# A change to a kernel

A Trainium2 kernel in raw Bass. Each change is traced through the code before it is run; then its result is given, and at the end why.

## The inputs

From the reference program:

~~~python
kernel_name = 'mk_lm_tower_d2_tok_ids256_r4_c89d5e'
~~~

The reference program's inputs, by name, type and shape:

~~~text
x: int32 [128, 128]
L0_tok_embed_table: float32 [25000, 150]
L0_tok_W1: float32 [75, 64]
L0_tok_b1: float32 [64]
L0_tok_W2: float32 [75, 64]
L0_tok_b2: float32 [64]
L0_tok_Wa: float32 [64, 1]
L0_tok_ba: float32 [1]
L0_attn_Wq: float32 [64, 64]
L0_attn_bq: float32 [64]
L0_attn_Wk: float32 [64, 64]
L0_attn_bk: float32 [64]
L0_attn_Wv: float32 [64, 64]
L0_attn_bv: float32 [64]
L0_attn_Wo: float32 [64, 64]
L0_attn_bo: float32 [64]
L0_ffn_ln1_w: float32 [64]
L0_ffn_ln2_w: float32 [64]
L0_ffn_wq: float32 [64, 64]
L0_ffn_wk: float32 [32, 64]
L0_ffn_wv: float32 [32, 64]
L0_ffn_wo: float32 [64, 64]
L0_ffn_router_w: float32 [8, 64]
L0_ffn_w1: float32 [8, 170, 64]
L0_ffn_w2: float32 [8, 64, 170]
L0_ffn_w3: float32 [8, 170, 64]
L1_attn_conv_w: float32 [64, 64, 5]
L1_attn_conv_b: float32 [64]
L1_attn_sqrt_beta: float32 [1, 1, 64]
L1_attn_ln_w: float32 [64]
L1_attn_ln_b: float32 [64]
L1_attn_q_w: float32 [64, 64]
L1_attn_q_b: float32 [64]
L1_attn_k_w: float32 [64, 64]
L1_attn_k_b: float32 [64]
L1_attn_v_w: float32 [64, 64]
L1_attn_v_b: float32 [64]
L1_attn_out_w: float32 [64, 64]
L1_attn_out_b: float32 [64]
L1_attn_gammas: float32 [8, 1, 1]
L1_ffn_attention_mask: float32 [8, 1, 1, 1024]
L1_ffn_wr: float32 [64, 1]
L1_ffn_br: float32 [1]
L1_ffn_w1: float32 [64, 256]
L1_ffn_b1: float32 [256]
L1_ffn_w2: float32 [256, 64]
L1_ffn_b2: float32 [64]
~~~

## The kernel

This version passes the check below. Parts that the changes do not touch are left out, as marked.

~~~python
from contextlib import ExitStack
import concourse.bass as bass
import numpy as np
from concourse import mybir
ALU = mybir.AluOpType
ACT = mybir.ActivationFunctionType
AX = mybir.AxisListType.X
F32 = mybir.dt.float32
BF16 = mybir.dt.bfloat16
I32 = mybir.dt.int32
P = 128
D = 64
GB = 4
W = GB * P
TILE = 2 * P
ROW = 2 * D + 2
BLANK = 13 * ROW
# ... lines 18 to 66 left out
def phase_embed_attend(nc, dram, H, ident, gathered, NB):
# ... lines 68 to 71 left out
    SLOTS = 4
# ... lines 73 to 76 left out
    with ExitStack() as ctx:
# ... lines 78 to 95 left out
        part = [m.sb(f"part{u}", [P, 2, GB, D]) for u in range(SLOTS)]
# ... lines 97 to 140 left out
        with nc.Block() as block:
# ... lines 142 to 317 left out
            def _(dve):
# ... lines 319 to 326 left out
                def body(unit):
# ... lines 328 to 380 left out
                    if on:
                        dve.wait_ge(S["gate_exp"], S.now(n))
                        nc.vector.tensor_scalar(gate[u][:], gate[u][:], 1.0, None, ALU.add).then_inc(S["gate_plus"], 1)
                        dve.wait_ge(S["gate_plus"], S.now(n))
                        nc.vector.reciprocal(gate[u][:], gate[u][:]).then_inc(S["gated"], 1)
                        dve.wait_ge(S["gated"], S.now(n))
                        for k in range(2):
                            nc.vector.tensor_tensor(part[u][:, k], grouped(b_part[k][:, 0:GB * KX], KX)[:, :, 0:D],
                                                    over(gate[u][:, k, :], D), ALU.mult)\
                                .then_inc(S["part1"] if k else S["part0"], 1)
                        dve.wait_ge(S["part1"], S.now(n))
                        dve.wait_ge(S["bias_added"], S.past(n))
                        nc.vector.tensor_tensor(h0[u][:], part[u][:, 0], part[u][:, 1], ALU.add)\
                            .then_inc(S["h0_made"], 1)
                        dve.wait_ge(S["h0_made"], S.now(n))
                        for b in range(GB):
                            done = nc.vector.bn_stats(st[u][:, b, :], h0[u][:, b, :])
                        done.then_inc(S["stats"], 1)
                        dve.wait_ge(S["stats"], S.now(n))
                        dve.wait_ge(S["rstd_made"], S.past(n))
                        dve.sem_inc(passed, 1)
                        for b in range(GB):
                            done = nc.vector.bn_aggr(mv[u][:, b, :], st[u][:, b, :])
                        done.then_inc(S["moments"], 1)
                pipeline(dve, body)
        m.clear_semaphores()
def phase_block_attention(nc, dram, H, rows, logits, slot, pair, sent, ident, NB):
    NH, HD, NKV = 4, 16, 2
    NE = dram["router"].shape[1]
    STRIP = P // NH
    NG = NB // GB
    NQ = 2 * NG
    HALF = W // 2
    KEPT = 6
    PT = 8
# ... lines 416 to 427 stand in the diff
        wv = m_.sb("f_wv", [P, NKV * HD])
        wo = m_.sb("f_wo", [P, D])
        ln1, ln2 = m_.sb("f_ln1", [P, 1]), m_.sb("f_ln2", [P, 1])
        router = m_.sb("f_router", [P, NE])
        rope_q, cos_k, sin_k = [m_.sb(name, [P, P]) for name in ("rope_q", "cos_k", "sin_k")]
        hide_f = m_.sb("hide_f", [P, P])
        hide, ident_b = m_.sb("hide", [P, P], BF16), m_.sb("ident_b", [P, P], BF16)
        mean = m_.sb("b_mean", [P, GB])
        hc = [m_.sb(f"b_hc{u}", [P, GB, D]) for u in range(2)]
        sq, sq2 = m_.sb("b_sq", [P, GB, D]), m_.sb("b_sq2", [P, GB, D])
        ss, rstd = m_.sb("b_ss", [P, GB]), m_.sb("b_rstd", [P, GB])
        rsq, msq, rms = m_.sb("b_rsq", [P, GB]), m_.sb("b_msq", [P, GB]), m_.sb("b_rms", [P, GB])
        x = [m_.sb(f"b_x{u}", [P, GB, D]) for u in range(KEPT)]
        xn = m_.sb("b_xn", [P, GB, D])
        xT = [m_.sb(f"b_xT{u}", [P, HALF]) for u in range(2)]
        q = [m_.sb(f"b_q{u}", [P, W]) for u in range(2)]
        k0 = [m_.sb(f"b_k0{u}", [P, W]) for u in range(2)]
        k1 = m_.sb("b_k1", [P, W])
        v = [m_.sb(f"b_v{u}", [P, GB, NKV, STRIP]) for u in range(2)]
        mx = [m_.sb(f"b_mx{u}", [P, 2, GB]) for u in range(2)]
        pr = [m_.sb(f"b_pr{u}", [P, 2, W]) for u in range(2)]
        pT = [m_.sb(f"b_pT{u}", [P, W]) for u in range(PT)]
        attT = m_.sb("b_attT", [P, W])
        inv = m_.sb("b_inv", [P, GB, NH])
        y, yT = m_.sb("b_y", [P, GB, D]), m_.sb("b_yT", [P, HALF])
        x2 = [m_.sb(f"b_x2{u}", [P, GB, D]) for u in range(2)]
        ss2 = m_.sb("b_ss2", [P, GB])
        flT = m_.sb("b_flT", [P, W])
        blank = m_.sb("b_blank", [P, BLANK])
        rank, lane = m_.sb("rank", [P, NE]), m_.sb("e_place", [P, 1])
        earlier, all_ones = m_.sb("e_earlier", [P, P]), m_.sb("e_ones", [P, P])
        ex, tie, pick, both, first = [m_.sb(f"r_{name}", [P, LONGEST, NE]) for name in ("ex", "tie", "pick", "both", "first")]
        top, total, slot_f = [m_.sb(f"r_{name}", [P, LONGEST]) for name in ("top", "total", "slot_f")]
        hot, upto, later_page = [m_.sb(f"r_{name}", [P, NP * LONGEST]) for name in ("hot", "upto", "later_page")]
        resets = m_.sb("r_resets", [P, NP * LONGEST])
        mine, seen, pages, more_pages, fresh, ends = [m_.sb(f"r_{name}", [P, NP]) for name in
                                                      ("mine", "seen", "pages", "more_pages", "fresh", "ends")]
        at_last, at_fresh, edge, shift, opened = [m_.sb(f"r_{name}", [P, NP]) for name in
                                                  ("at_last", "at_fresh", "edge", "shift", "opened")]
        next_page, page_pair, found, free = [m_.sb(f"r_{name}", [P, 1]) for name in
                                             ("next_page", "page_pair", "found", "free")]
        past, spread_pair = m_.sb("r_past", [P, NP]), m_.sb("r_spread_pair", [P, P])
        counts = m_.sb("r_counts", [P, 2 * NP])
        bS = m_.ps("b_S", [P, 2, 512])
        bT, bO = m_.ps("b_T", [P, 512]), m_.ps("b_O", [P, 512])
        XA, XB = m_.ps("b_XA", [P, 2, 512]), m_.ps("b_XB", [P, 2, 512])
        loaded, ready = m_.sem("b_loaded"), m_.sem("b_ready")
        blanked, cleared = m_.sem("b_blanked"), m_.sem("b_cleared")
        route, seen_max, likely = m_.sem("r_route"), m_.sem("r_seen_max"), m_.sem("r_likely")
        counted, summed, taken, slotted = [m_.sem(f"r_{name}") for name in ("counted", "summed", "taken", "slotted")]
        diagonal, pair_spread, scattered = m_.sem("r_diagonal"), m_.sem("r_pair_spread"), m_.sem("r_scattered")
        cells = sent.shape[0] // P * sent.shape[1]
        assert cells % BLANK == 0
        U = {name: m_.sem(f"b_{name}") for name in
             ("scored", "max_made", "shifted", "exped", "turned", "pT_kept")}
        G = {name: m_.sem(f"bg_{name}") for name in
             ("summed", "mean_made", "centred", "squared", "spread", "log_var", "rstd_made", "x_made", "rstd_sq",
              "msq_made", "log_msq", "rms_made", "xn_made", "x_turned", "xT_kept", "q_made", "q_kept", "k0_made",
              "k0_kept", "k1_made", "k1_kept", "k_made", "v_made", "v_kept", "attended", "attT_kept", "back",
              "inv_sum", "y_made", "y_turned", "yT_kept", "out_made", "x2_made", "h_made", "squared2", "spread2",
              "log_ss", "rms2_made", "flat_half", "flat_made", "flat_turned", "flT_kept", "routed",
              "logits_kept")}
        LOADS, READY = 12 + 8 + 3, 14 + 1
        FIRST, LAST = -7, NQ + 8
# ... lines 492 to 502 stand in the diff
                eng.wait_ge(G[name], min(n, NG - 1) + 1)
        def cols(b):
            return slice(b * P, (b + 1) * P)
        def place(b):
            return b % 2, slice(b // 2 * P, (b // 2 + 1) * P)
        def halves(bank, width):
            return bank[:, :, 0:width]
        def natural(tile):
            return tile.rearrange("p (i h) d -> p h i d", h=2)
        with nc.Block() as block:
            @block.sync
            def _(sp):
                for dst, name in ((wq, "f_wq"), (wk, "f_wk"), (wkp, "f_wkp"), (wv, "f_wv"), (wo, "f_wo"),
                                  (ln1, "f_ln1"), (ln2, "f_ln2"), (router, "router")):
                    for half in range(2):
                        sp.dma_start(dst[half * D:(half + 1) * D, :], dram[name]).then_inc(loaded, 16)
                for dst, name in ((rope_q, "rope_q"), (cos_k, "cos_k"), (sin_k, "sin_k"), (hide_f, "hide"),
                                  (rank, "rank"), (earlier, "earlier"), (lane, "place")):
                    sp.dma_start(dst[:], dram[name]).then_inc(loaded, 16)
                sp.wait_ge(blanked, 1)
                by_part = sent.rearrange("(p r) c -> p (r c)", p=P)
                for k in range(cells // BLANK):
                    sp.dma_start(by_part[:, k * BLANK:(k + 1) * BLANK], blank[:]).then_inc(cleared, 16)
                sp.wait_ge(scattered, 16 * NB)
# ... lines 527 to 541 stand in the diff
                    m, j = K // 2, K % 2
                    for k in range(3):
                        if done < NB and ready_at[batch_of[done]] <= K:
                            send(batch_of[done], done)
                            done += 1
                    if j == 0:
                        n = m + 3
                        if there(n):
                            pool.wait_ge(G["summed"], n + 1)
                            pool.tensor_scalar(mean[:], mean[:], 1.0 / D, None, ALU.mult).then_inc(G["mean_made"], 1)
                            pool.wait_ge(G["mean_made"], n + 1)
                            pool.tensor_tensor(hc[n % 2][:], H[:, n * GB:(n + 1) * GB, :], over(mean[:], D),
                                               ALU.subtract).then_inc(G["centred"], 1)
                        n = m + 2
                        if there(n):
                            pool.wait_ge(G["rms_made"], n + 1)
                            pool.wait_ge(G["x_made"], n + 1)
                            after(pool, "x_turned", n - 1)
                            pool.tensor_tensor(xn[:], x[n % KEPT][:], over(rms[:], D), ALU.mult)\
                                .then_inc(G["xn_made"], 1)
                        n = m - 3
                        if there(n):
                            pool.wait_ge(G["x2_made"], n + 1)
                            hs = H[:, n * GB:(n + 1) * GB, :]
                            pool.tensor_tensor(hs, hs, x2[n % 2][:], ALU.add).then_inc(G["h_made"], 1)
                    else:
                        n = m - 3
                        if there(n):
                            pool.wait_ge(G["rms2_made"], n + 1)
                            for half in range(2):
                                pool.tensor_tensor(rows[:, n * GB:(n + 1) * GB, half * D:(half + 1) * D],
                                                   x2[n % 2][:], over(ss2[:], D), ALU.mult)\
                                    .then_inc(G["flat_made" if half else "flat_half"], 1)
                        n = m + 1
# ... lines 576 to 587 left out
            @block.tensor
            def _(pe):
                pe.wait_ge(ready, READY)
                def scores(K):
                    m, j = K // 2, K % 2
                    s = m % 2
                    if j == 0:
                        pe.wait_ge(G["q_kept"], m + 1)
                        pe.wait_ge(G["k_made"], m + 1)
                    if K >= 1:
                        pe.wait_ge(U["shifted"], K)
                    for e in range(2):
                        nc.tensor.matmul(bS[:, e, :], ident_b[:], hide[:, None, :].to_broadcast([P, GB, P]),
                                         start=True, stop=False)
                    for b in range(GB):
                        half, c = place(b)
                        c = slice(half * HALF + c.start, half * HALF + c.stop)
                        for e in range(2):
                            r = slice(STRIP * (2 * j + e), STRIP * (2 * j + e + 1))
                            last = nc.tensor.matmul(bS[:, e, cols(b)], q[s][r, c], k0[s][r, c], start=False,
                                                    stop=(b == GB - 1))
                    last.then_inc(U["scored"], 1)
                def turn(K, e):
                    w = 2 * K + e
                    pe.wait_ge(U["exped"], K + 1)
                    if w >= 1:
                        pe.wait_ge(U["pT_kept"], w)
                    if K % 2 and e == 0:
                        after(pe, "y_made", K // 2 - 1)
                    for b in range(GB):
                        last = nc.tensor.transpose(bT[:, cols(b)], pr[K % 2][:, e, cols(b)], ident[:])
                    last.then_inc(U["turned"], 1)
                def values(n):
                    pe.wait_ge(U["pT_kept"], NH * (n + 1))
# ... lines 622 to 628 stand in the diff
                        for h in range(NH):
                            last = nc.tensor.matmul(bO[STRIP * h:STRIP * (h + 1), cols(b)],
                                                    v[n % 2][:, 2 * half + b // 2, h * NKV // NH, :],
                                                    pT[(NH * n + h) % PT][:, cols(b)], start=True, stop=True)
                    last.then_inc(G["attended"], 1)
                def project(bank, weight, n, made):
                    for half in range(2):
                        r = slice(half * D, (half + 1) * D)
                        last = nc.tensor.matmul(bank[:, half, 0:HALF], weight[r, :], xT[n % 2][r, :],
                                                start=True, stop=True)
                    last.then_inc(G[made], 1)
                def by_token(bank, rows, weight, width, made):
                    for i in range(GB // 2):
                        for half in range(2):
                            r = slice(half * D, (half + 1) * D)
                            last = nc.tensor.matmul(bank[:, half, i * width:(i + 1) * width],
                                                    rows[r, i * P:(i + 1) * P], weight[r, :], start=True, stop=True)
                    last.then_inc(G[made], 1)
                def turn_pairs(bank, tile, made):
                    for i in range(GB // 2):
                        last = nc.tensor.transpose(bank[:, 0, cols(i)],
                                                   tile[:, 2 * i:2 * i + 2, :].rearrange("p b d -> p (b d)"), ident[:])
                    last.then_inc(G[made], 1)
                def count(r):
                    pe.wait_ge(counted, r + 1)
                    nc.tensor.matmul(bO[:, 0:NP], earlier[:], mine[:], start=True, stop=True)
                    nc.tensor.matmul(bO[:, NP:2 * NP], all_ones[:], mine[:], start=True, stop=True)\
                        .then_inc(summed, 1)
# ... lines 657 to 663 stand in the diff
                        scores(K)
                    if j == 0:
                        if 0 <= K - 1 < NQ:
                            turn(K - 1, 0)
                        if there(m - 2):
                            pe.wait_ge(G["y_made"], m - 1)
                            after(pe, "q_kept", m + 1)
                            after(pe, "flT_kept", m - 4)
                            after(pe, "yT_kept", m - 3)
                            turn_pairs(XB, y, "y_turned")
                        if 0 <= K - 1 < NQ:
                            turn(K - 1, 1)
                        if there(m - 4):
                            pe.wait_ge(G["flT_kept"], m - 3)
                            after(pe, "yT_kept", m - 2)
                            for b in range(GB):
                                half, _ = place(b)
                                r = slice(half * D, (half + 1) * D)
                                last = nc.tensor.matmul(XB[:, half, b // 2 * NE:(b // 2 + 1) * NE], flT[r, cols(b)],
                                                        router[r, :], start=True, stop=True)
                            last.then_inc(G["routed"], 1)
                        if there(m + 1):
                            pe.wait_ge(G["xT_kept"], m + 2)
                            after(pe, "x2_made", m - 3)
                            after(pe, "v_kept", m)
                            project(XA, wk, m + 1, "k0_made")
                            after(pe, "q_kept", m + 1)
                            after(pe, "yT_kept", m - 2)
                            after(pe, "logits_kept", m - 4)
                            project(XB, wkp, m + 1, "k1_made")
                    else:
                        if there(m - 1):
                            values(m - 1)
# ... lines 697 to 737 left out
                count(BATCHES - 1)
# ... lines 739 to 742 left out
            def _(act):
                act.preload_act_table_set("natural_log_exp_and_others")
                act.wait_ge(ready, READY)
                def likelihoods(r):
                    act.wait_ge(seen_max, r + 1)
                    e = ex[:, 0:GB * (ENDS[r] - STARTS[r]), :]
# ... lines 749 to 755 left out
                for K in range(FIRST, LAST + 1):
                    m, j = K // 2, K % 2
                    if j == 0:
# ... lines 759 to 773 left out
                        if there(n):
                            act.wait_ge(G["routed"], n + 1)
                            nc.scalar.activation(natural(logits[:, n * GB:(n + 1) * GB, :]),
                                                 halves(XB, 2 * NE).rearrange("p h (i e) -> p h i e", e=NE), ACT.Copy)\
# ... lines 778 to 804 left out
                        if 0 <= K - 1 < NQ:
                            keep(K - 1, 1)
                    if 0 <= K < NQ:
                        act.wait_ge(U["shifted"], K + 1)
                        nc.scalar.activation(pr[K % 2][:], pr[K % 2][:], ACT.Exp).then_inc(U["exped"], 1)
                    if j == 0:
                        n = m + 3
                        if there(n):
                            act.wait_ge(G["spread"], n + 1)
                            after(act, "x_made", n - 1)
                            after(act, "msq_made", n - 1)
                            nc.scalar.activation(rstd[:], ss[:], ACT.Ln, scale=1.0 / D, bias=1e-5)\
                                .then_inc(G["log_var"], 1)
                            act.wait_ge(G["log_var"], n + 1)
                            nc.scalar.activation(rstd[:], rstd[:], ACT.Exp, scale=-0.5).then_inc(G["rstd_made"], 1)
                        n = m - 3
                        if there(n):
                            act.wait_ge(G["spread2"], n + 1)
                            nc.scalar.activation(ss2[:], ss2[:], ACT.Ln, scale=1.0 / D, bias=1e-6)\
                                .then_inc(G["log_ss"], 1)
                            act.wait_ge(G["log_ss"], n + 1)
                            nc.scalar.activation(ss2[:], ss2[:], ACT.Exp, scale=-0.5).then_inc(G["rms2_made"], 1)
                    else:
                        n = m - 2
                        if there(n):
                            act.wait_ge(G["x2_made"], n + 1)
                            after(act, "spread2", n - 1)
                            nc.scalar.activation(sq2[:], x2[n % 2][:], ACT.Square).then_inc(G["squared2"], 1)
                        n = m + 3
                        if there(n):
                            act.wait_ge(G["msq_made"], n + 1)
                            after(act, "xn_made", n - 1)
                            nc.scalar.activation(rms[:], msq[:], ACT.Ln, bias=1e-6).then_inc(G["log_msq"], 1)
# ... lines 838 to 844 stand in the diff
            def _(dve):
                nc.vector.memset(blank[:], 0.0).then_inc(blanked, 1)
                dve.wait_ge(loaded, 16 * LOADS)
                for w, g in ((wq, ln1), (wk, ln1), (wkp, ln1), (wv, ln1), (router, ln2)):
                    nc.vector.tensor_scalar(w[:], w[:], g[:, 0:1], None, ALU.mult).then_inc(ready, 1)
                nc.vector.tensor_copy(hide[:], hide_f[:]).then_inc(ready, 1)
                nc.vector.tensor_copy(ident_b[:], ident[:]).then_inc(ready, 1)
                for s in range(2):
                    nc.vector.memset(v[s][:, :, :, HD:HD + 1], 1.0).then_inc(ready, 1)
                    nc.vector.memset(v[s][:, :, :, HD + 1:], 0.0).then_inc(ready, 1)
                nc.vector.memset(H[:, NB:NB + 3 * GB, :], 0.0).then_inc(ready, 1)
                nc.vector.memset(ss2[:], 0.0).then_inc(ready, 1)
                nc.vector.memset(rstd[:], 0.0).then_inc(ready, 1)
                nc.vector.memset(all_ones[:], 1.0).then_inc(ready, 1)
                steps = [0]
                def step(ins):
                    steps[0] += 1
                    ins.then_inc(route, 1)
                    dve.wait_ge(route, steps[0])
                for tile in (seen, pages, at_last, next_page, page_pair):
                    step(nc.vector.memset(tile[:], 0.0))
                dve.wait_ge(ready, READY)
                def take_counts(r):
                    dve.wait_ge(summed, r + 1)
                    nc.vector.tensor_copy(counts[:], bO[:, 0:2 * NP]).then_inc(taken, 1)
                    dve.wait_ge(taken, r + 1)
                def send_to_pages(r, part):
                    n = GB * (ENDS[r] - STARTS[r])
                    blocks = slice(GB * STARTS[r], GB * ENDS[r])
                    lg = logits[:, blocks, :]
                    e_, t_, p_, b_, f_ = [t[:, 0:n, :] for t in (ex, tie, pick, both, first)]
                    top_, total_ = top[:, 0:n], total[:, 0:n]
                    ranks = rank[:, None, :].to_broadcast([P, n, NE])
                    h_, u_, l_ = [t[:, 0:NP * n].rearrange("p (q b) -> p q b", b=n) for t in (hot, upto, later_page)]
                    if part == 0:
# ... lines 880 to 931 stand in the diff
                                                     (TILE - 1) / TILE - 0.5 + 0.5 / TILE, ALU.mult, ALU.add))
                        step(nc.vector.tensor_scalar(more_pages[:], more_pages[:], WHOLE, None, ALU.add))
                        step(nc.vector.tensor_scalar(more_pages[:], more_pages[:], WHOLE, None, ALU.subtract))
                        step(nc.vector.tensor_tensor(fresh[:], more_pages[:], pages[:], ALU.subtract))
                        step(nc.vector.tensor_tensor_scan(ends[:], all_ones[:, 0:NP], fresh[:], 0.0, ALU.mult, ALU.add))
                        step(nc.vector.tensor_scalar(ends[:], ends[:], next_page[:, 0:1], None, ALU.add))
                        step(nc.vector.tensor_tensor(at_fresh[:], ends[:], more_pages[:], ALU.subtract))
                        step(nc.vector.tensor_scalar(at_fresh[:], at_fresh[:], float(TILE), None, ALU.mult))
# ... lines 940 to 951 stand in the diff
                        step(nc.vector.tensor_scalar(opened[:], fresh[:], 0.5, None, ALU.is_ge))
                        step(nc.vector.tensor_tensor(opened[:], opened[:], shift[:], ALU.mult))
                        step(nc.vector.tensor_tensor(at_last[:], at_last[:], opened[:], ALU.add))
                        step(nc.vector.tensor_copy(pages[:], more_pages[:]))
                        step(nc.vector.tensor_scalar(past[:], ends[:], lane[:, 0:1], None, ALU.is_le))
                        step(nc.vector.tensor_reduce(found[:], past[:], AX, ALU.add))
                        step(nc.vector.scalar_tensor_tensor(found[:], found[:], float(NP - 1), page_pair[:], ALU.min,
                                                            ALU.subtract))
                        step(nc.vector.tensor_tensor(free[:], next_page[:], lane[:], ALU.is_le))
                        step(nc.vector.tensor_tensor(found[:], found[:], free[:], ALU.mult))
                        step(nc.vector.tensor_tensor(page_pair[:], page_pair[:], found[:], ALU.add))
                        step(nc.vector.tensor_copy(next_page[:], ends[:, NP - 1:NP]))
                def rope(n, dst, bank, table, made, kept):
                    dve.wait_ge(G[made], n + 1)
                    nc.vector.tensor_tensor(dst[:].rearrange("p (h i t) -> p h i t", h=2, t=P),
                                            halves(bank, HALF).rearrange("p h (i t) -> p h i t", t=P),
                                            table[:, None, None, :].to_broadcast([P, 2, 2, P]), ALU.mult)\
                        .then_inc(G[kept], 1)
# ... lines 970 to 976 stand in the diff
                        if there(n):
                            sums = bT[:].rearrange("p (b h e) -> p b h e", h=NH, e=STRIP)
                            dve.wait_ge(G["back"], n + 1)
                            nc.vector.reciprocal(inv[:], sums[:, :, :, HD]).then_inc(G["inv_sum"], 1)
                            dve.wait_ge(G["inv_sum"], n + 1)
                            after(dve, "y_turned", n - 1)
                            nc.vector.tensor_tensor(y[:].rearrange("p b (h e) -> p b h e", h=NH), sums[:, :, :, 0:HD],
                                                    inv[:, :, :, None].to_broadcast([P, GB, NH, HD]), ALU.mult)\
                                .then_inc(G["y_made"], 1)
                        n = m + 1
                        if there(n):
                            if n >= 2:
                                dve.wait_ge(U["scored"], 2 * (n - 1))
                            rope(n, q[n % 2], XB, rope_q, "q_made", "q_kept")
                    else:
                        n = m + 1
                        if there(n):
                            if n >= 2:
                                dve.wait_ge(U["scored"], 2 * (n - 1))
                            rope(n, k0[n % 2], XA, cos_k, "k0_made", "k0_kept")
                            after(dve, "k_made", n - 1)
                            rope(n, k1, XB, sin_k, "k1_made", "k1_kept")
                    if 0 <= K < NQ:
                        u = K % 2
                        dve.wait_ge(U["scored"], K + 1)
                        nc.vector.tensor_reduce(mx[u][:].rearrange("p e b -> p (e b)"),
                                                bS[:].rearrange("p e (b t) -> p (e b) t", t=P), AX, ALU.max)\
                            .then_inc(U["max_made"], 1)
                        dve.wait_ge(U["max_made"], K + 1)
                        if K >= 2:
                            dve.wait_ge(U["turned"], 2 * (K - 1))
                        nc.vector.tensor_tensor(pr[u][:].rearrange("p e (b t) -> p (e b) t", t=P),
                                                bS[:].rearrange("p e (b t) -> p (e b) t", t=P),
                                                over(mx[u][:].rearrange("p e b -> p (e b)"), P), ALU.subtract)\
                            .then_inc(U["shifted"], 1)
                    if j == 0:
                        n = m + 3
                        if there(n):
                            dve.wait_ge(G["squared"], n + 1)
                            after(dve, "msq_made", n - 1)
                            nc.vector.tensor_reduce(ss[:], sq[:], AX, ALU.add).then_inc(G["spread"], 1)
                        n = m - 3
                        if there(n):
                            dve.wait_ge(G["squared2"], n + 1)
                            after(dve, "flat_made", n - 1)
                            nc.vector.tensor_reduce(ss2[:], sq2[:], AX, ALU.add).then_inc(G["spread2"], 1)
                    else:
                        n = m - 2
                        if there(n):
                            dve.wait_ge(G["out_made"], n + 1)
                            after(dve, "h_made", n - 2)
                            after(dve, "flat_made", n - 2)
                            nc.vector.tensor_tensor(natural(x2[n % 2][:]),
                                                    halves(XA, 2 * D).rearrange("p h (i d) -> p h i d", d=D),
                                                    natural(x[n % KEPT][:]), ALU.add).then_inc(G["x2_made"], 1)
                        n = m + 3
                        if there(n):
                            dve.wait_ge(G["rstd_made"], n + 1)
                            nc.vector.tensor_tensor(rsq[:], rstd[:], rstd[:], ALU.mult).then_inc(G["rstd_sq"], 1)
                            dve.wait_ge(G["rstd_sq"], n + 1)
                            after(dve, "log_msq", n - 1)
                            nc.vector.scalar_tensor_tensor(msq[:], ss[:], 1.0 / D, rsq[:], ALU.mult, ALU.mult)\
                                .then_inc(G["msq_made"], 1)
                        n = m + 4
                        if there(n):
                            after(dve, "centred", n - 1)
                            nc.vector.tensor_reduce(mean[:], H[:, n * GB:(n + 1) * GB, :], AX, ALU.add)\
                                .then_inc(G["summed"], 1)
# ... lines 1045 to 1051 stand in the diff
                dve.wait_ge(pair_spread, 1)
                step(nc.vector.tensor_scalar(spread_pair[:], bO[:, 0:P], float(P), lane[:, 0:1], ALU.mult, ALU.add))
                step(nc.vector.tensor_copy(pair[:], spread_pair[:, 0:NT]))
        m_.clear_semaphores()
def phase_experts(nc, dram, pair, sent, back_rows, ident, NB):
    NT = pair.shape[1]
    WIDE = dram["pair_w"].shape[1]
    HALF = P // 2
    KEEP_X, KEEP_W, KEEP_Y = 9, 5, 3
    AHEAD, EARLY = 4, 6
    with ExitStack() as ctx:
        m = Mem(nc, ctx)
        ln2 = m.sb("e_ln2", [P, 1])
        xt = [m.sb(f"e_xt{u}", [P, 2, ROW]) for u in range(KEEP_X)]
        wt = [m.sb(f"e_wt{u}", [P, WIDE]) for u in range(KEEP_W)]
        xT = [m.sb(f"e_xT{u}", [P, TILE]) for u in range(2)]
        act1, hid = [[m.sb(f"e_{name}{u}", [P, 3, TILE])[:] for u in range(2)] for name in ("act", "hid")]
        yT = [m.sb(f"e_yT{u}", [P, TILE]) for u in range(2)]
        yw = [m.sb(f"e_yw{u}", [P, 2, 2, D]) for u in range(2)]
        ys = [m.sb(f"e_ys{u}", [P, 2, D]) for u in range(KEEP_Y)]
        bX = [m.ps(f"e_X{u}", [P, 512]) for u in range(2)]
        b1, b3 = m.ps("e_h1", [P, 2, 512]), m.ps("e_h3", [P, 2, 512])
        bY, bB = m.ps("e_Y", [P, 512]), m.ps("e_B", [P, 512])
        loaded = m.sem("e_loaded")
        x_loaded = [m.sem(f"e_x_loaded{u}") for u in range(KEEP_X)]
        w_loaded = [m.sem(f"e_w_loaded{u}") for u in range(KEEP_W)]
        stored = [m.sem(f"e_stored{u}") for u in range(KEEP_Y)]
        x_turned, xT_kept = m.sem("e_x_turned"), m.sem("e_xT_kept")
        wide_made, tail_made = m.sem("e_wide_made"), m.sem("e_tail_made")
        wide_act, tail_act = m.sem("e_wide_act"), m.sem("e_tail_act")
        wide_hid, tail_hid = m.sem("e_wide_hid"), m.sem("e_tail_hid")
        y_made, yT_kept, y_back = m.sem("e_y_made"), m.sem("e_yT_kept"), m.sem("e_y_back")
        weighted, joined = m.sem("e_weighted"), m.sem("e_joined")
        LOADS = 1
# ... lines 1086 to 1237 left out
def phase_decay_attention(nc, dram, H, slot, back_rows, ident, NB):
    HD, NH = 8, 8
    STRIP = 32
    QUAD = P // STRIP
    TAPS = dram["d_conv"].shape[1]
    PADT = TAPS - 1
    HALF = P // 2
# ... lines 1245 to 1247 left out
    NQ = NG * PAIRS
    KEEP_V, KEEP_P, KEEP_T, KEEP_M = 3, 3, 8, 2
    KEEP_Q, KEEP_D = 3, 3
    with ExitStack() as ctx:
# ... lines 1252 to 1303 left out
        FIRST, LAST = -24, NQ + 8
# ... lines 1305 to 1319 left out
        with nc.Block() as block:
# ... lines 1321 to 1328 left out
            def _(pool):
                pool.wait_ge(ready, READY)
                for K in range(FIRST, LAST + 1):
# ... lines 1332 to 1397 left out
            def _(pe):
# ... lines 1399 to 1429 left out
                def values(i):
# ... lines 1431 to 1436 left out
                    def weigh_values(g, S):
                        rows = slice(0, P) if S else slice(g * HALF, (g + 1) * HALF)
                        for side in range(2):
                            b = 2 * g + side
                            at = (g * P if S else 2 * P) + side * HALF
                            for e in range(QUAD):
                                last = nc.tensor.matmul(bO[e * STRIP:(e + 1) * STRIP,
                                                           b * P + S * HALF:b * P + (S + 1) * HALF],
                                                        vs[rows, b if S else GB + side, QUAD * c + e, :],
                                                        pT[(QUAD * i + e) % KEEP_T][rows, at:at + HALF],
# ... lines 1447 to 1453 left out
                def turn_pairs(bank, at, tile, made):
                    for g in range(2):
                        last = nc.tensor.transpose(bank[:, at + g * P:at + (g + 1) * P],
# ... lines 1457 to 1465 left out
                for K in range(FIRST, LAST + 1):
# ... lines 1467 to 1543 left out
            def _(act):
# ... lines 1545 to 1561 left out
                for K in range(FIRST, LAST + 1):
# ... lines 1563 to 1652 left out
            def _(dve):
# ... lines 1654 to 1716 left out
                for K in range(FIRST, LAST + 1):
# ... lines 1718 to 1772 left out
                    if K % 2 and quad_there(i):
# ... lines 1774 to 1780 left out
                        part = y[n % 2][:].rearrange("p b (c h e) -> p b c h e", c=2, h=QUAD)[:, :, c]
                        nc.vector.scalar_tensor_tensor(part, sums[:, :, :, 0:HD], notfirst[:, 0:1],
# ... lines 1783 to 1806 left out
def phase_selected_mlp(nc, dram, out, H, ident, NB):
    HID = dram["g_w1"].shape[1]
# ... lines 1809 to 2057 left out
def tower(nc, dram, out, NB):
    NE = dram["router"].shape[1]
    with ExitStack() as ctx:
# ... lines 2061 to 2071 left out
        NP = NE * (NE - 1) // 2
        tiles = (NB * P + NP * (TILE - 1)) // TILE
        sent = nc.dram_tensor("sent_rows", (tiles * TILE, ROW), F32, kind="Internal").ap()
        back_rows = nc.dram_tensor("back_rows", (tiles * TILE, D), F32, kind="Internal").ap()
        slot, pair = m.sb("slot", [P, NB], I32), m.sb("pair", [P, tiles], I32)
        with ExitStack() as moe:
            m2 = Mem(nc, moe)
            rows = m2.sb("moe_rows", [P, NB, ROW])
            logits = m2.sb("logits", [P, NB, NE])
# ... lines 2081 to 2084 left out
def lay_out(inputs):
# ... lines 2086 to 2122 left out
    NE, HID = g["L0_ffn_w1"].shape[:2]
    REST = HID - P
    pairs = [(i, j) for i in range(NE) for j in range(i + 1, NE)]
    table = np.zeros((len(pairs), P, 3 * P + 3 * D), np.float32)
    for k, both in enumerate(pairs):
        for half, w in enumerate((g["L0_ffn_w1"], g["L0_ffn_w3"])):
            part = table[k, half * D:(half + 1) * D]
            for i, e in enumerate(both):
                part[:, i * P:(i + 1) * P] = w[e, :P].T
                part[:, 2 * P + i * D:2 * P + i * D + REST] = w[e, P:].T
# ... lines 2133 to 2139 left out
    a["rank"] = np.tile(np.arange(NE, 0, -1), (P, 1)).astype(np.float32)
# ... lines 2141 to 2185 left out
def kernel(**inputs):
# ... lines 2187 to 2192 left out
    for name, a in laid.items():
        arrays[f"in_{name}"] = a
        dram[name] = nc.dram_tensor(f"in_{name}", a.shape, mybir.dt.from_np(a.dtype), kind="ExternalInput").ap()
# ... lines 2196 to 2199 left out
~~~

## The check

Each version is built for the chip and then run in the instruction-level simulator with its race detector on. The run must end, and the outputs must be finite and agree with the reference within bounds. A version can fail by a data race, a semaphore race, a deadlock, NaN or inf, wrong values, a read of memory that it has not written, or a refusal by the build. The simulator fills memory that was never written with NaN and refuses most reads of bytes that still belong to an earlier tile.

## Change 1, to the kernel above

~~~diff
--- before.py
+++ after.py
@@ -416,12 +416,13 @@
     NP = NE * (NE - 1) // 2
     NT = pair.shape[1]
     WHOLE = 1.5 * 2 ** 23
-    ENDS = (10, 18, 24, 29, 32)
+    ENDS = (9, 17, 24, 29, 32)
     STARTS = (0,) + ENDS[:-1]
     BATCHES = len(ENDS)
     assert ENDS[-1] == NG and NT <= P
     LONGEST = GB * max(b - a for a, b in zip(STARTS, ENDS))
-    PARTS = 10
+    PARTS, COUNTING = 15, 12
+    BEGIN, PACE = (28, 44, 60, 68), (1, 1, 2, 3)
     with ExitStack() as ctx:
         m_ = Mem(nc, ctx)
         wq, wk, wkp = [m_.sb(f"f_{name}", [P, P]) for name in ("wq", "wk", "wkp")]
@@ -492,11 +493,10 @@
         def there(n):
             return 0 <= n < NG
         def routing(K):
-            for r in range(BATCHES):
-                at = K - 2 * (ENDS[r] - 1 + GB) - 3
-                pace = 2 if r == BATCHES - 2 else 1
-                if r < BATCHES - 1 and 0 <= at * pace < PARTS:
-                    return r, [at * pace + k for k in range(pace)]
+            for r in range(BATCHES - 1):
+                at = (K - BEGIN[r]) * PACE[r]
+                if 0 <= at < PARTS:
+                    return r, list(range(at, min(at + PACE[r], PARTS)))
             return None, []
         def after(eng, name, n):
             if n >= 0:
@@ -527,15 +527,15 @@
             @block.gpsimd
             def _(pool):
                 pool.wait_ge(ready, READY)
-                pool.wait_ge(cleared, 16 * (cells // BLANK))
                 def send(r, b):
+                    if b == 0:
+                        pool.wait_ge(cleared, 16 * (cells // BLANK))
                     if b == GB * STARTS[r]:
                         pool.wait_ge(slotted, r + 1)
                         pool.wait_ge(G["flat_made"], ENDS[r])
                     pool.indirect_dma_start(sent, bass.IndirectOffsetOnAxis(ap=slot[:, b:b + 1], axis=0),
                                             rows[:, b, :], None).then_inc(scattered, 16)
-                ready_at = [2 * (ENDS[r] - 1 + GB) + 3 + (PARTS // 2 if r == BATCHES - 2 else PARTS) + 1
-                            for r in range(BATCHES)]
+                ready_at = [BEGIN[r] + -(-PARTS // PACE[r]) + 1 for r in range(BATCHES - 1)] + [LAST + 1]
                 batch_of = [r for r in range(BATCHES) for b in range(GB * STARTS[r], GB * ENDS[r])]
                 done = 0
                 for K in range(FIRST, LAST + 1):
@@ -622,7 +622,7 @@
                     pe.wait_ge(G["v_kept"], n + 1)
                     after(pe, "attT_kept", n - 1)
                     r, parts = routing(2 * (n + 1))
-                    if PARTS - 3 in parts:
+                    if COUNTING in parts:
                         pe.wait_ge(taken, r + 1)
                     for b in range(GB):
                         half, _ = place(b)
@@ -657,7 +657,7 @@
                 for K in range(FIRST, LAST + 1):
                     m, j = K // 2, K % 2
                     r, parts = routing(K)
-                    if PARTS - 3 in parts:
+                    if COUNTING in parts:
                         after(pe, "attT_kept", m - 2)
                         count(r)
                     if 0 <= K < NQ:
@@ -838,7 +838,7 @@
                             act.wait_ge(G["log_msq"], n + 1)
                             nc.scalar.activation(rms[:], rms[:], ACT.Exp, scale=-0.5).then_inc(G["rms_made"], 1)
                     r, parts = routing(K)
-                    if 2 in parts:
+                    if 3 in parts:
                         likelihoods(r)
                 likelihoods(BATCHES - 1)
             @block.vector
@@ -880,52 +880,56 @@
                         dve.wait_ge(G["logits_kept"], ENDS[r])
                         step(nc.vector.tensor_reduce(top_, lg, AX, ALU.max))
                         nc.vector.tensor_tensor(e_, lg, over(top_, NE), ALU.subtract).then_inc(seen_max, 1)
+                    if part == 1:
                         step(nc.vector.tensor_tensor(t_, lg, over(top_, NE), ALU.is_equal))
                         step(nc.vector.tensor_tensor(t_, t_, ranks, ALU.mult))
-                    if part == 1:
+                    if part == 2:
                         step(nc.vector.tensor_reduce(top_, t_, AX, ALU.max))
                         step(nc.vector.tensor_tensor(b_, t_, over(top_, NE), ALU.is_equal))
                         step(nc.vector.scalar_tensor_tensor(p_, b_, -1e30, lg, ALU.mult, ALU.add))
                         step(nc.vector.tensor_reduce(top_, p_, AX, ALU.max))
-                    if part == 2:
+                    if part == 3:
                         step(nc.vector.tensor_tensor(t_, p_, over(top_, NE), ALU.is_equal))
+                    if part == 4:
                         step(nc.vector.tensor_tensor(t_, t_, ranks, ALU.mult))
                         step(nc.vector.tensor_reduce(top_, t_, AX, ALU.max))
+                    if part == 5:
                         step(nc.vector.tensor_tensor(p_, t_, over(top_, NE), ALU.is_equal))
                         step(nc.vector.tensor_tensor(b_, b_, p_, ALU.add))
-                    if part == 3:
+                    if part == 6:
                         starts = resets[:, 0:NP * n].rearrange("p (q b) -> p q b", b=n)[:, :, 0:1]
                         step(nc.vector.memset(resets[:, 0:NP * n], 1.0))
                         step(nc.vector.memset(starts, 0.0))
+                    if part in (6, 7):
                         by_expert = b_.rearrange("p b e -> p e b")
-                        at = 0
-                        for e in range(NE - 1):
+                        for e in range(2) if part == 6 else range(2, NE - 1):
                             more = NE - 1 - e
+                            at = e * NE - e * (e + 1) // 2
                             last = nc.vector.tensor_tensor(h_[:, at:at + more, :], by_expert[:, e + 1:NE, :],
                                                            by_expert[:, e:e + 1, :].to_broadcast([P, more, n]), ALU.mult)
-                            at += more
                         step(last)
-                    if part == 4:
+                    if part == 8:
                         step(nc.vector.tensor_tensor_scan(upto[:, 0:NP * n], resets[:, 0:NP * n], hot[:, 0:NP * n], 0.0,
                                                           ALU.mult, ALU.add))
                         nc.vector.tensor_copy(mine[:], u_[:, :, n - 1]).then_inc(counted, 1)
+                    if part == 9:
                         step(nc.vector.tensor_tensor(t_, b_, ranks, ALU.mult))
                         step(nc.vector.tensor_reduce(top_, t_, AX, ALU.max))
                         step(nc.vector.tensor_tensor(f_, t_, over(top_, NE), ALU.is_equal))
-                    if part == 5:
+                    if part == 10:
                         dve.wait_ge(likely, r + 1)
                         step(nc.vector.tensor_reduce(total_, e_, AX, ALU.add))
                         step(nc.vector.tensor_tensor(e_, e_, b_, ALU.mult))
                         step(nc.vector.tensor_reduce(top_, e_, AX, ALU.add))
                         step(nc.vector.scalar_tensor_tensor(top_, total_, 1e-9, top_, ALU.mult, ALU.add))
                         step(nc.vector.reciprocal(top_, top_))
-                    if part == 6:
+                    if part == 11:
                         step(nc.vector.tensor_tensor(e_, e_, over(top_, NE), ALU.mult))
                         step(nc.vector.tensor_tensor(t_, e_, f_, ALU.mult))
                         step(nc.vector.tensor_tensor(e_, e_, t_, ALU.subtract))
+                    if part == 12:
                         step(nc.vector.tensor_reduce(rows[:, blocks, 2 * D], t_, AX, ALU.add))
                         step(nc.vector.tensor_reduce(rows[:, blocks, 2 * D + 1], e_, AX, ALU.add))
-                    if part == 7:
                         step(nc.vector.tensor_tensor(mine[:], counts[:, 0:NP], seen[:], ALU.add))
                         step(nc.vector.tensor_tensor(seen[:], counts[:, NP:2 * NP], seen[:], ALU.add))
                         step(nc.vector.tensor_scalar(more_pages[:], seen[:], 1.0 / TILE,
@@ -940,12 +944,12 @@
                         step(nc.vector.tensor_tensor(shift[:], at_fresh[:], at_last[:], ALU.subtract))
                         step(nc.vector.scalar_tensor_tensor(mine[:], mine[:], -1.0, at_last[:], ALU.add, ALU.add))
                         step(nc.vector.scalar_tensor_tensor(edge[:], pages[:], float(TILE), at_last[:], ALU.mult, ALU.add))
-                    if part == 8:
+                    if part == 13:
                         step(nc.vector.tensor_tensor(u_, u_, over(mine[:], n), ALU.add))
                         step(nc.vector.tensor_tensor(l_, u_, over(edge[:], n), ALU.is_ge))
                         step(nc.vector.tensor_tensor(l_, l_, over(shift[:], n), ALU.mult))
                         step(nc.vector.tensor_tensor(u_, u_, l_, ALU.add))
-                    if part == 9:
+                    if part == 14:
                         step(nc.vector.tensor_tensor(u_, u_, h_, ALU.mult))
                         step(nc.vector.tensor_reduce(slot_f[:, 0:n], u_.rearrange("p q b -> p b q"), AX, ALU.add))
                         nc.vector.tensor_copy(slot[:, blocks], slot_f[:, 0:n]).then_inc(slotted, 1)
@@ -970,7 +974,7 @@
                 for K in range(FIRST, LAST + 1):
                     m, j = K // 2, K % 2
                     r, parts = routing(K)
-                    if PARTS - 3 in parts:
+                    if COUNTING in parts:
                         take_counts(r)
                     if j == 0:
                         n = m - 2
@@ -1045,7 +1049,7 @@
                     for part in parts:
                         send_to_pages(r, part)
                 for part in range(PARTS):
-                    if part == PARTS - 3:
+                    if part == COUNTING:
                         take_counts(BATCHES - 1)
                     send_to_pages(BATCHES - 1, part)
                 nc.vector.tensor_scalar(spread_pair[:], ident[:], page_pair[:, 0:1], None, ALU.mult).then_inc(diagonal, 1)
~~~

### Trace

1. The diff, in order.
   - Constants: `ENDS` goes from (10, 18, 24, 29, 32) to (9, 17, 24, 29, 32). `PARTS` goes from 10 to 15, with `COUNTING = 12`, and `BEGIN` and `PACE` are new. `LONGEST` sizes ex, tie, pick, hot, upto, resets.
   - `routing(K)`: the start and pace come from tables.
   - Pool: the wait on `cleared` moves into `send` at b == 0, and `ready_at` is rewritten.
   - PE: the guards in `values` and in the loop use `COUNTING`; bank bO, semaphores counted, summed, taken.
   - ACT: `likelihoods(r)` fires on part 3 instead of 2; ex, seen_max, likely.
   - DVE: eight of the ten old parts are split or merged into 15, with a formula for `at`. `take_counts` is placed by `COUNTING`, in the loop and in the tail.

2. Sizes. Batch lengths are 9, 8, 7, 5, 3, so `LONGEST` is 36; it was 40. Every tile sized by it shrinks. `ENDS[-1]` stays 32 = NG, so NQ = 64 and LAST = 72. NE follows from `cells % BLANK == 0`: cells = 2·tiles·ROW must divide by 13·ROW. With NB = 128 and NE = 8, NP = 28 and tiles = (16384 + 7140)//256 = 91, and 182 = 14·13.

3. Routing windows.
   - r=0: at = K−28, K = 28..42.
   - r=1: K = 44..58.
   - r=2: at = 2(K−60), K = 60..67. The last list is `range(14, min(16, 15))` = [14].
   - r=3: at = 3(K−68), K = 68..72. The last list is [12, 13, 14].
   
   Is any part dropped at the loop end? The loops run `range(FIRST, LAST + 1)`, which includes 72, so all 15 parts of r=3 are issued. The windows do not overlap, so the early return hides no batch.

4. Does part 0 start before its logits can exist? It waits `G["logits_kept"]` for `ENDS[r]`. PE routes n = m−4 at even K: n = 8 at K = 24, n = 16 at 40, n = 23 at 54, n = 28 at 64. Starts are 28, 44, 60, 68. The old formula would give 27, 43, 57, 67 for these ENDS, so each start is later than it. The wait cannot depend on a later trip of DVE.

5. bO. Part 12 falls at K = 40, 56, 66 and 72. Could one be odd, so that `values`, which asks `routing(2 * (n + 1))`, misses it? All four are even. At K = 40, PE waits attT_kept for n = 18, that is 19, before `count(0)`. `values(18)` was issued at K = 39. `values(19)` at K = 41 evaluates routing(40), finds 12, and waits `taken` ≥ 1, so it cannot overwrite counts before the DVE copy. K = 56 is the same with n = 26 and 27.
   
   At K = 66, the wait is for attT_kept 32, and `values(31)` was the last, at K = 65. At K = 72, `min(34, 31) + 1` is again 32. The next `count` writes bO only after `counted`, which DVE raises after its own wait on `taken`. So no two engines meet in the bank, which the Trainium skill's PSUM page says would be an error even between two reads.

6. Counting order and deadlock. `count(r)` waits `counted`, raised in part 8. Part 8 is at K = 36, 52, 64 ([8, 9]) and 70 ([6, 7, 8]); counting comes at 40, 56, 66 and 72. DVE waits `summed` at the start of the counting trip, and `counted` was issued at the end of an earlier trip, so no cycle forms. In the tail, `take_counts` stands before part 12, after part 8.

7. `mine` and `counts`. Part 8 copies into `mine`; PE reads it; part 12 overwrites it. Old part 7 did that overwrite, and the guard was `PARTS - 3` = 7. Now guard and overwrite both belong to 12. `take_counts` waits `summed` before part 12, so PE has finished reading. The copy of `counts` is also waited through `taken`.

8. Exponentials. Part 0 writes e_ with `seen_max`; ACT runs at the trip holding part 3: K = 31, 47, 61, 69. Part 10 waits `likely`: K = 38, 54, 65, 71. Does a part between 0 and 10 touch e_? Parts 1 to 9 use lg, ranks, t_, p_, b_, f_, top_, h_, resets, u_ and mine. None names e_. The next batch's part 0 rewrites ex only after the stepped reads of part 12. The body of `likelihoods` is left out beyond its wait and slice, and the diff leaves it alone.

9. top_ in part 0. The e_ subtraction reads top_ without a step, and part 2 overwrites top_. The stepped t_ operations of part 1 lie between. VectorE is strict FIFO by the skill's TensorE page, but the skill's VectorE page warns that a same-engine read-after-write needs a semaphore. Here the hazard is write-after-read, with two completed later operations between. It closes at `dve.wait_ge(route, steps[0])`.

10. Values carried across the new cuts.
    - t_ of part 1 feeds part 2, t_ of part 3 feeds part 4, and top_ of part 4 feeds part 5; each is stepped.
    - top_ of part 9 is consumed inside it for f_. Part 10 makes a new top_, which part 11 uses.
    - t_ and e_ of part 11 feed part 12.
    
    The pipeline work between parts uses other tiles: sq, ss, x2, mx, pr, y.

11. The `at` formula. e·NE − e(e+1)/2 with NE = 8 gives 0, 7, 13, 18, 22, 25, 27. The old running sum adds 7, 6, 5, 4, 3, 2 and gives the same. Part 6 covers e = 0 and 1, rows 0..12; part 7 covers e = 2..6, rows 13..27. Together they fill all 28 rows before the scan in part 8. `last` is bound in both parts, and each ends with a step. `b_` was stepped in part 5. `resets` is written in part 6 for 28·n entries, with n ≤ 36, inside its tile.

12. Paging arithmetic. Merging old part 7 into part 12 keeps the statement order, and part 13 then uses mine, edge and shift as before. Larger or smaller batches change only which rows land where. State is carried by seen, pages, at_last, next_page and page_pair, and total pages per pair depend on totals alone.

13. The move of `cleared`. Can a scatter land before the blanking DMAs? Sends go in order of b and the first is b = 0, which waits `16 * (cells // BLANK)` = 224. All later sends stand behind it on the same issuing queue. The earlier Pool work writes mean, hc, xn, x, k0, H and rows and reads these and rms, rstd, x2, ss2 and k1, none of which the clearing DMAs touch: they read blank and write sent. The wait is for the full increments of all 14 DMAs, as the skill's DMA page requires.

14. `ready_at` = 44, 60, 69, 74, 73. The slot copies are at K = 42, 58, 67, 72. Would Pool stall on itself for `flat_made`? n = 8 is issued at K = 23, n = 16 at 39, n = 23 at 53, n = 28 at 63, all earlier. The inversion 74 > 73 has no effect, since `done` walks the blocks in order and neither value is reached in the loop. The code after the Pool loop is left out. Batches 3 and 4 already missed the old loop (old values 73 and 84), so for these two nothing new depends on it.
    
    A send reads slot and rows after `slotted`. Part 12's row writes were stepped before that increment.

15. Weighing. No changed wait lost its increment, and no cut separates a producer from its guard. The riskiest access is PE's `count(r)` into bO at K = 40, 56, 66, 72, beside `values`. It closes by `if COUNTING in parts: pe.wait_ge(taken, r + 1)` with even K, and by the attT_kept wait. The second risk is the scatter against the blanking, closed by the wait at b == 0. The forecast is a pass, with some doubt left for the lines left out.

Verdict before the run: it passes the check (chance of passing: 90 in 100).

### Result

The version passed the check. It also gave the right result on a Trainium2 chip.

## Why change 1 passed

A near version deadlocked:

~~~text
DeadlockException: Deadlock detected!
simulate(): machine quiescent with 17 timeline(s) still parked — deadlock:
  Core 0: ACT waits for DVE, DVE waits for PE, PE waits for ACT.
  The program has branches, so an instruction said to be still to come may never run.
  Core 0: ACT is stuck at I-9552 (Activation, kernel.py:749): r_seen_max (Sem154) is 2 and must be >= 3. DVE I-11398 (TensorTensor, kernel.py:882) would add 1, but comes 100 instructions after I-11226, where DVE is stuck; 1 more instruction would add to it.
  Core 0: DVE is stuck at I-11226 (Te
~~~

From that version to this one:

~~~diff
--- before.py
+++ after.py
@@ -423,5 +423,5 @@
     LONGEST = GB * max(b - a for a, b in zip(STARTS, ENDS))
     PARTS, COUNTING = 15, 12
-    BEGIN, PACE = (28, 44, 58, 68), (1, 1, 2, 3)
+    BEGIN, PACE = (28, 44, 60, 68), (1, 1, 2, 3)
     with ExitStack() as ctx:
         m_ = Mem(nc, ctx)
~~~

`routing(K)` returns the first batch whose window contains K, so the windows must be disjoint. Here they are: batch 1 holds K = 44..58, batch 2 holds 60..67, batch 3 holds 68..72. Every one of the 15 parts is issued, and `BEGIN, PACE = (28, 44, 60, 68), (1, 1, 2, 3)` is the line that keeps it so.

The near version differs only in `BEGIN[2] = 58`. At K = 58 batch 1 gives at = 14, which passes `0 <= at < PARTS`, so `return r, list(...)` hands back batch 1's part 14. Batch 2's parts 0 and 1 are never issued. At K = 59 its parts are [2, 3], so `if 3 in parts: likelihoods(r)` makes ACT wait for `seen_max` ≥ 3.

Only batches 0 and 1 have incremented it. That is the message's "is 2 and must be >= 3". The TensorTensor named as still to come is the increment in part 0, by the code batch 3's, and the "1 more instruction" is batch 4's. DVE cannot reach it, because it waits for PE and PE waits for ACT; which of their semaphores these are, the cut message does not show.

The deciding rule comes from the code: one batch per K, lowest first. The message confirms the missing increment.

The trace in hindsight. The forecast was right. Step 3 decided it: "The windows do not overlap, so the early return hides no batch", with 58 and 60 as neighbouring ends.

Step 1 is false in "eight of the ten old parts are split or merged": six are (0, 2, 3, 4, 6, 7), while 1, 5, 8 and 9 are only renumbered.

Step 2 is false in "NE follows from `cells % BLANK == 0`": NE = 6 also fits, with NP = 15, tiles = 78 and 156 = 12·13. NE = 8 is given by the input shapes (`L0_ffn_router_w` is [8, 64]), and on it the row numbers of step 11 and the 14 DMAs and the 224 of step 13 rest; the formula itself holds for any NE.

Step 8 rested partly on the omitted body of `likelihoods`; the pass settles that doubt for this run.

To carry over. When a dispatch function returns the first matching batch for a trip, list each batch's first and last trip after changing its start, length or pace. A one-trip overlap silently drops the later batch's parts for that trip, and any semaphore increment they carried.
